# A change to a kernel

A Trainium2 kernel in raw Bass. Each change is traced through the code before it is run; then its result is given, and at the end why.

## The inputs

From the reference program:

~~~python
kernel_name = 'mk_conv_preact_d2_conv_nhwc128_r4_1607e8'
~~~

The reference program's inputs, by name, type and shape:

~~~text
x: float32 [1, 96, 96, 32]
L0_conv_mask: float32 [1, 96, 96]
L0_conv_ln_gamma: float32 [32]
L0_conv_ln_beta: float32 [32]
L0_conv_w_bias: float32 [4, 32]
L0_conv_wq: float32 [4, 32, 32]
L0_conv_wk: float32 [4, 32, 32]
L0_conv_wv: float32 [4, 32, 32]
L0_conv_wg: float32 [4, 32, 32]
L0_conv_bg: float32 [4, 32]
L0_conv_wo: float32 [32, 128]
L0_conv_bo: float32 [32]
L1_conv_mask: float32 [1, 96, 96]
L1_conv_ln_in_w: float32 [32]
L1_conv_ln_in_b: float32 [32]
L1_conv_a_g_w: float32 [32, 32]
L1_conv_a_g_b: float32 [32]
L1_conv_a_p_w: float32 [32, 32]
L1_conv_a_p_b: float32 [32]
L1_conv_b_g_w: float32 [32, 32]
L1_conv_b_g_b: float32 [32]
L1_conv_b_p_w: float32 [32, 32]
L1_conv_b_p_b: float32 [32]
L1_conv_g_w: float32 [32, 32]
L1_conv_g_b: float32 [32]
L1_conv_ln_out_w: float32 [32]
L1_conv_ln_out_b: float32 [32]
L1_conv_z_w: float32 [32, 32]
L1_conv_z_b: float32 [32]
~~~

## The kernel

This version passes the check below. Parts that the changes do not touch are left out, as marked.

~~~python
from contextlib import ExitStack
import concourse.bass as bass
from concourse import mybir
N = 96
C = 32
H = 4
HD = H * C
COPIES = 4
P = 128
TOKENS = N * N
GROUP = 4
BLOCKS = N // GROUP
GN = GROUP * N
BODY = 8
PAIRS = N // 2
SLOTS = 3
U_SLOTS = 3
GATES = 3
VALUES = 2
PW = (GATES + VALUES) * C
BANK = 512
QUADS = BLOCKS // 4
# ... lines 23 to 26 left out
FIRST_STACK = 4
# ... lines 28 to 31 left out
def triangle_kernel(nc, x, mask0, gamma0, beta0, w_bias, wq, wk, wv, wg, bg, wo, bo,
# ... lines 33 to 40 left out
    with ctx:
        def sb(name, shape, dt=f32):
            return ctx.enter_context(nc.sbuf_tensor(name, shape, dt))
        def sem(name):
            return ctx.enter_context(nc.semaphore(name))
# ... lines 46 to 53 left out
        x_stack = sb("x_stack", [P, GROUP, BLOCKS, N], f32r)
        ident = sb("ident", [P, P])
# ... lines 56 to 68 left out
        tri_in = sb("tri_in", [HD, C])
        tri_in2 = sb("tri_in2", [C, C])
# ... lines 71 to 75 left out
        norm_in = sb("norm_in", [6, C])
        norm_wide = sb("norm_wide", [6, C, GROUP])
        gb = sb("gb", [P, 6])
        rows_in = sb("rows_in", [2, PW + C])
# ... lines 80 to 84 left out
        w_all = sb("w_all", [P, 3 * HD + H + 6 + C])
# ... lines 86 to 90 left out
        members = sb("members", [P, GROUP])
        wb_diag = sb("wb_diag", [P, H, GROUP])
# ... lines 93 to 95 left out
        tri_b = sb("tri_b", [P, PW + C], f32r)
        rows_hi = sb("rows_hi", [2, PW + C], f32r)
        lo_row = sb("lo_row", [2, 1])
# ... lines 99 to 102 left out
        u_split = sb("u_split", [P, U_SLOTS, 2, GN], f32r)
        u_full = sb("u_full", [P, GN])
        u_st = sb("u_st", [P, 2, H, GROUP, N], f32r)
        pair_bias = sb("pair_bias", [N, H, N])
        bias_hi = sb("bias_hi", [P, H, N], f32r)
        bias_lo = sb("bias_lo", [P, 2, GROUP, H, N], f32r)
# ... lines 109 to 117 left out
        x_t = shared[:, 0:BLOCKS * N].rearrange("p (b j) -> p b j", j=N)
# ... lines 119 to 121 left out
        x_parts = shared[:, BLOCKS * N:3 * BLOCKS * N].rearrange("p (t b j) -> p t b j", t=2, j=N)
# ... lines 123 to 147 left out
        mask_flat = gate_sb[C:C + 2 * GROUP].rearrange("p b f c -> p (b f c)")[:, 0:BLOCKS * N].rearrange(
# ... lines 149 to 153 left out
        bias_t = gate_sb[0:GROUP * H].rearrange("p b f c -> p (b f c)")[:, 0:BLOCKS * N].rearrange(
            "p (b j) -> p b j", j=N)
        psum = ctx.enter_context(nc.psum_tensor("psum", [P, 8 * BANK], f32))
        banks = [psum[:, n * BANK:(n + 1) * BANK] for n in range(8)]
        bank_ug = banks[0]
        bank_o = banks[1]
        bank_w = banks[7]
# ... lines 161 to 166 left out
        weights2_loaded = sem("weights2_loaded")
# ... lines 168 to 171 left out
        consts_made = sem("consts_made")
# ... lines 173 to 176 left out
        scales_ready = sem("scales_ready")
        prep_mm = sem("prep_mm")
        prep_copied = sem("prep_copied")
        prep2_mm = sem("prep2_mm")
        prep2_copied = sem("prep2_copied")
        rows_split = sem("rows_split")
        mask_split = sem("mask_split")
        mask_spread = sem("mask_spread")
        res_copied = sem("res_copied")
        stacks_made = sem("stacks_made")
# ... lines 187 to 193 left out
        var_ready = sem("var_ready")
        root_ready = sem("root_ready")
# ... lines 196 to 201 left out
        tri_stack_mm = sem("tri_stack_mm")
        tri_stack_copied = sem("tri_stack_copied")
# ... lines 204 to 213 left out
        z_prep_copied = sem("z_prep_copied")
        const_gated = sem("const_gated")
        root_inverted = sem("root_inverted")
# ... lines 217 to 224 stand in the diff
        bias_spread = [sem(f"bias_spread{n}") for n in range(2)]
        bias_ready = sem("bias_ready")
        bias_copy = sem("bias_copy")
# ... lines 228 to 233 stand in the diff
        g_ready = sem("g_ready")
        scores_done = sem("scores_done")
        max_ready = sem("max_ready")
# ... lines 237 to 258 left out
        def need(eng, s, value):
            if value > 0:
                eng.wait_ge(s, value)
# ... lines 262 to 265 left out
        U_EARLY = 3
        U_BEFORE = 5
        O_AFTER, Y_AFTER = 4, 6
# ... lines 269 to 285 stand in the diff
            return 4 + q % RES_BANKS
        Z_AFTER = 5
# ... lines 288 to 294 stand in the diff
        WEIGHT_DMAS = 16 * (7 + GROUP + len(norm_rows))
        WEIGHT2_DMAS = 16 * (3 + len(tri_weights) + len(tri_biases))
        def projection_bank(n, f):
            return banks[GROUP * (n % 2) + f]
        def projections(n, at):
            first = GROUP * (n % 2)
            outs = psum[0:N, first * BANK:(first + GROUP) * BANK].rearrange("p (f x) -> p f x", f=GROUP)[:, :, 0:TRIO * PW]
            return outs.rearrange("p f (b c) -> p f b c", b=TRIO)[:, :, :, at]
        def trio(n):
            return slice(TRIO * n, TRIO * n + TRIO)
        def z_bank(q):
            return banks[4 + q] if q < 4 else banks[q - 2]
        def store(eng, f, quads):
# ... lines 308 to 313 stand in the diff
                eng.dma_start(pair_bias[:, h, :], bias_t[h * GROUP:(h + 1) * GROUP]).then_inc(bias_spread[n], 16)
        inverse = tok[:, 3].rearrange("j b f -> j (b f)").rearrange("j (f b) -> j b f", f=GROUP)
        def scale_gates(eng, q):
            at = slice(4 * q, 4 * q + 4)
            return eng.tensor_tensor(gate_sb[:, at], gate_sb[:, at], inverse[:, at].unsqueeze(3).to_broadcast([N, 4, GROUP, C]),
                                     ALU.mult)
        def add_residual(eng, q):
            at = slice(4 * q, 4 * q + 4)
            return eng.tensor_tensor(square[:, at], square[:, at], res[:, at], ALU.add)
        block = ctx.enter_context(nc.Block())
        @block.sync
        def _(sp):
            for half in range(2):
                at = slice(half * BLOCKS // 2, (half + 1) * BLOCKS // 2)
                for f in range(GROUP):
                    sp.dma_start(xt[:, at, f, :],
                                 x[0, f * BLOCKS:(f + 1) * BLOCKS][at].rearrange("b j c -> j b c")).then_inc(x_loaded[half], 16)
            for n, v in enumerate(norm_rows):
                sp.dma_start(norm_in[n:n + 1, :], row(v)).then_inc(weights_loaded, 16)
            sp.dma_start(mask1_in[:, :], mask1[0]).then_inc(weights2_loaded, 16)
            sp.dma_start(tri_in2[:, :], b_p_w).then_inc(weights2_loaded, 16)
            sp.dma_start(wz_in[:, :], z_w).then_inc(weights2_loaded, 16)
            for n, w in enumerate(tri_weights):
# ... lines 337 to 376 stand in the diff
                else:
                    sp.wait_ge(out_more, POOL_QUADS)
                for f in range(GROUP // 2):
                    store(sp, f, quads)
            sp.wait_ge(stored, 16 * len(PIECES) * GROUP)
        @block.gpsimd
        def _(pool):
            pool.memset(ident[:, :], 0.0).then_inc(ident_zeroed, 1)
            pool.wait_ge(ident_zeroed, 1)
            pool.affine_select(out=ident[:, :], in_=ident[:, :], compare_op=ALU.not_equal, fill=1.0,
# ... lines 387 to 401 left out
            for to, w in ((wk_wide, wk_in.rearrange("d h c -> d (h c)")), (wv_wide, wv_in[:, :]), (wg_wide, wg_in[:, :])):
                rows, columns = w.shape
                pool.tensor_copy(to.rearrange("p (c k) -> p c k", k=COPIES),
                                 w.unsqueeze(2).to_broadcast([rows, columns, COPIES])).then_inc(copied_fourfold, 1)
            def step_pool(k):
                if live(k - 1):
                    at = probs[:, (k - 1) % SLOTS]
                    rows = slice(2 * (k - 1) % BODY, 2 * (k - 1) % BODY + 2)
                    pool.wait_ge(rden_ready, k)
                    pool.tensor_tensor(at, at, rden[:, rows, :].unsqueeze(3).to_broadcast([N, 2, H, N]),
                                       ALU.mult).then_inc(probs_ready, 1)
# ... lines 413 to 423 stand in the diff
            pool.wait_ge(z_prep_copied, 1)
            for n in range(SETS):
                product = gate_const[:, n % 2, 0:TRIO]
                pool.wait_ge(gates_ready, 2 * n + 2)
                constant = z_const.rearrange("j (f c) -> j f c", f=GROUP)[:, None, :, :].to_broadcast([N, TRIO, GROUP, C])
# ... lines 429 to 448 left out
        def _(act):
# ... lines 450 to 464 left out
            def res_copy(q):
                act.wait_ge(raw_transposed, QUADS + q + 1)
                act.activation(res[:, 4 * q:4 * q + 4].rearrange("j b f c -> j (b f c)"), banks[res_bank(q)][0:N, :],
                               ACT.Copy).then_inc(res_copied, 1)
            def load_table(n, function):
                act.activation(table[:, n:n + 1], ident[0:1, 0:1], function)
            def norm_front(layer):
                if not layer:
                    for q in range(QUADS):
                        raw_copy(q)
                    first_weights()
# ... lines 476 to 482 stand in the diff
                    first_copies()
                if layer:
# ... lines 485 to 505 stand in the diff
                act.activation(tok[:, 2, at], tok[:, 1, at], ACT.Sqrt).then_inc(root_ready, 1)
            def zn_copy(q):
                act.wait_ge(transposed, QUADS + q + 1)
                act.activation(zn_t[:, 4 * q:4 * q + 4, :].rearrange("p b j -> p (b j)"), banks[turn_bank(q, 1)][:, 0:GN],
                               ACT.Identity, scale=w_all[:, PW:PW + 1], bias=w_all[:, PW + 1:PW + 2]).then_inc(zn_ready, 1)
            def first_weights():
                act.wait_ge(weights_loaded, WEIGHT_DMAS)
                act.activation(wq_in[:, :, :], wq_in[:, :, :], ACT.Copy, scale=float(C) ** -0.5).then_inc(wq_scaled, 1)
                act.activation(w_wide[0:H], wb_in[:, :].unsqueeze(2).to_broadcast([H, C, GROUP]), ACT.Copy)
                act.activation(norm_wide[:, :, :], norm_in[:, :].unsqueeze(2).to_broadcast([6, C, GROUP]),
                               ACT.Copy).then_inc(widened, 1)
# ... lines 517 to 522 stand in the diff
            def second_diagonals(f):
                of = members[:, f:f + 1]
                act.wait_ge(prep2_mm, 1)
                act.activation(tri_z[:, f, :], bank_w[:, 0:C], ACT.Copy, scale=of)
                if f == GROUP - 1:
# ... lines 528 to 554 stand in the diff
            def step_act(k):
                if live(k):
                    act.wait_ge(max_ready, k + 1)
                    need(act, t_done, k + 1 - SLOTS)
                    for n in range(2):
                        r = 2 * k + n
                        for h in range(H):
                            e = act.activation(probs[:, k % SLOTS, n, h], bank_s[r % 4][0:N, h * N:(h + 1) * N], ACT.Exp,
                                               bias=neg_max[:, r % BODY, h:h + 1], accum_out=den[:, r % BODY, h:h + 1])
# ... lines 564 to 568 left out
                        res_copy(q)
            def gate_of(g, p):
# ... lines 571 to 581 stand in the diff
            for k in range(STEPS):
                step_act(k)
# ... lines 584 to 590 stand in the diff
                need(act, ab_ready, n - 1)
                act.activation(gates_ab[:, n % 2], projections(n, slice(0, VALUES * C)), ACT.Sigmoid).then_inc(gates_ready, 1)
                act.activation(gate_sb[:, trio(n)].rearrange("j b f c -> j f b c"),
                               projections(n, slice(VALUES * C, GATES * C)), ACT.Sigmoid).then_inc(gates_ready, 1)
            load_table(4, ACT.Sqrt)
            for b in range(TRI_BANKS):
                act.wait_ge(deviated, b + 1)
                act.activation(squares[:, b], deviations[:, b], ACT.Square).then_inc(tri_squared, 1)
                act.activation(tri_t[:, :, b * GROUP:(b + 1) * GROUP, :].rearrange("p b h f -> p h f b"),
                               banks[4 + b % 4][0:N, 0:GN].rearrange("p (h f b) -> p h f b", h=GROUP, f=GROUP),
                               ACT.Copy).then_inc(tri_copied, 1)
            for q in range(QUADS):
# ... lines 603 to 609 stand in the diff
                act.wait_ge(z_gated, q + 1)
                for b in range(4 * q, 4 * q + 4):
                    for f in range(GROUP):
                        scaled = act.activation(square[:, b, f], square[:, b, f], ACT.Copy, scale=inverse[:, b, f:f + 1])
                scaled.then_inc(scaled_more, 1)
            for quads in PIECES:
                if quads[0]:
                    act.wait_ge(out_ready, quads[-1] + 1 - POOL_QUADS)
# ... lines 618 to 622 left out
        def _(dve):
            chain = [0]
            def link(ins):
                chain[0] += 1
                ins.then_inc(dve_chain, 1)
                dve.wait_ge(dve_chain, chain[0])
            def split(dst, hi, src, lows):
                return dve.scalar_tensor_tensor(dst, hi.bitcast(f32), lows, src, ALU.mult, ALU.add)
# ... lines 631 to 636 left out
            dve.tensor_reduce(members[:, :], ident[:, :].rearrange("p (c f) -> p f c", f=GROUP), AX.X,
                              ALU.add).then_inc(consts_made, 1)
            dve.wait_ge(consts_made, 1)
# ... lines 640 to 643 left out
            dve.tensor_scalar(averaging[:, :, :], per_channel[:, None, :].to_broadcast([P, GROUP, C]), 1.0 / TOKENS,
                              None, ALU.mult).then_inc(consts_made, 1)
            dve.tensor_tensor(centering[:, :, :], ident[:, :].rearrange("p (f c) -> p c f", f=GROUP),
                              per_member[:, None, :].to_broadcast([P, C, GROUP]), ALU.subtract).then_inc(consts_made, 1)
            dve.tensor_scalar(lo_row[:, :], ident[0:2, 1:2], -1.0, None, ALU.mult)
            link(dve.memset(ident_r[N:P, :].bitcast(f32), 0.0))
            dve.memset(ident_r[N:N + 2, :].bitcast(f32), 1.0).then_inc(consts_made, 1)
            def norm_front(layer):
# ... lines 652 to 660 left out
                dve.tensor_scalar(by_channel(1), bank_stat[:, 0:1], -1.0, None, ALU.mult).then_inc(mean_ready, 1)
                dve.wait_ge(mean_ready, layer + 1)
# ... lines 663 to 669 stand in the diff
                if not layer:
# ... lines 671 to 693 stand in the diff
                dve.scalar_tensor_tensor(z_centering.rearrange("p (c f) -> p c f", f=GROUP),
                                         members[:, None, :].to_broadcast([P, C, GROUP]), -1.0 / C,
                                         ident[:, :].rearrange("p (c f) -> p c f", f=GROUP), ALU.mult, ALU.add)
                dve.tensor_scalar(z_scaled, tri_z[:, :, :].rearrange("p f c -> p (f c)"), gb[:, 4:5], None, ALU.mult)
                dve.tensor_copy(beta_wide, gb[:, 5:6].to_broadcast([P, N])).then_inc(z_prepared, 1)
            def weight_stacks():
                dve.wait_ge(prep_copied, 1)
                link(dve.tensor_copy(w_hi[:, :], w_all[:, 0:3 * HD]))
                for n, dst in enumerate((wa_st, wv_st, wg_st)):
                    to = dst[:, :] if n else dst[:, :].rearrange("p (c h) -> p h c", h=H)
                    hi, w = (t[:, n * HD:(n + 1) * HD] for t in (w_hi, w_all))
                    if not n:
                        hi, w = (v.rearrange("p (h c) -> p h c", h=H) for v in (hi, w))
                    split(to, hi, w, lo_w[:, 0:1]).then_inc(stacks_made, 1)
# ... lines 708 to 715 left out
            def tri_statistics():
# ... lines 717 to 727 left out
                link(dve.tensor_reduce(total, sum_parts.rearrange("j h i -> j i h"), AX.X, ALU.add))
                link(dve.scalar_tensor_tensor(mean_square, total, -1.0 / C, total, ALU.mult, ALU.mult))
                dve.wait_ge(squares_added, TRI_BANKS - 2)
                dve.wait_ge(tri_squared, TRI_BANKS)
                link(dve.tensor_tensor(square_parts, square_parts, squares[:, TRI_BANKS - 1], ALU.add))
                link(dve.tensor_reduce(square_total, square_parts.rearrange("j h i -> j i h"), AX.X, ALU.add))
                link(dve.tensor_tensor(square_total, square_total, mean_square, ALU.add))
# ... lines 735 to 741 stand in the diff
                at = slice(4 * b, 4 * b + 4)
                dve.wait_ge(x_t_ready, b + 1)
                link(dve.tensor_copy(x_parts[:, 0, at, :].bitcast(f32r), x_t[:, at, :]))
# ... lines 745 to 762 stand in the diff
            link(dve.tensor_copy(bias_hi[0:N], pair_bias[:, :, :]))
# ... lines 764 to 771 stand in the diff
                first = 4 + 2 * k % 4
                scores = psum[0:N, first * BANK:(first + 2) * BANK].rearrange("p (r x) -> p r x", r=2)[:, :, 0:H * N]
# ... lines 774 to 776 left out
            def step_dve(k):
# ... lines 778 to 789 left out
                if k % 2 and U_EARLY <= g < BLOCKS:
                    dve.wait_ge(u_done, g + 1)
                    dve.wait_ge(u_lo, g)
                    dve.tensor_copy(u_full[:, :], bank_ug[:, 0:GN]).then_inc(u_copied, 1)
# ... lines 794 to 796 left out
                if k % 2 == 0 and 0 <= g < BLOCKS:
                    dve.wait_ge(pv_done, 2 * g + 2)
                    dve.wait_ge(g_ready, g + 1)
                    dve.scalar_tensor_tensor(o_sb[:, g % 2].rearrange("p i q -> p (i q)"),
                                             g_sb[:, g % 2].rearrange("p i q -> p (i q)"), 1.0, bank_o[:, 0:GN],
                                             ALU.add, ALU.mult).then_inc(o_ready, 1)
                if k % 2 == 0 and 0 <= y < BLOCKS:
# ... lines 804 to 809 stand in the diff
            dve.wait_ge(prep2_copied, 1)
            mask_rows = mask1_t[:, :].rearrange("p (f b) -> p f b", f=GROUP)
            def mask_values(n):
                dve.wait_ge(proj_done, n + 1)
                need(dve, ab_ready, n + 1 - MASKED)
                dve.tensor_tensor(masked[n % MASKED], projections(n, slice(GATES * C, PW)),
                                  mask_rows[:, :, trio(n)].unsqueeze(3).to_broadcast([N, GROUP, TRIO, VALUES * C]),
# ... lines 817 to 835 left out
        def _(pe):
            pe.wait_ge(ones_made, 1)
            def idle_products(bank, count):
                for _ in range(count):
                    pe.matmul(banks[bank][0:N, 0:PW + C], ones_r[:, :], tri_b[:, 0:PW + C], start=True, stop=True)
# ... lines 841 to 844 left out
            def to_groups(at, w, moving):
                for f in range(GROUP):
                    mm = pe.matmul(bank_w[f * C:(f + 1) * C, at], w, moving, start=True, stop=True)
                return mm
# ... lines 849 to 860 left out
            def norm_front(layer):
# ... lines 862 to 869 left out
                if layer:
                    idle_products(IDLE_BANKS[0], IDLE[1])
                else:
                    idle_products(7, IDLE_FIRST[0])
                if layer:
                    pe.wait_ge(res_copied, RES_EARLY)
                pe.wait_ge(chan_total, layer + 1)
# ... lines 877 to 882 stand in the diff
                    idle_products(IDLE_BANKS[0], IDLE[2])
                pe.wait_ge(chan_squared, layer + 1)
                pe.matmul(bank_stat[:, 1:2], mean, stat[:, QUADS + 2:QUADS + 3],
                          start=True, stop=True).then_inc(chan_mm, 1)
                if not layer:
                    more_weights()
                    idle_products(IDLE_BANKS[0], IDLE_FIRST[1])
                else:
                    idle_products(IDLE_BANKS[0], IDLE[3])
# ... lines 892 to 899 left out
                if layer:
                    pe.wait_ge(z_prepared, 1)
                    z_weights = tri_z[:, :, :].rearrange("p f c -> p (f c)")
                    pe.matmul(bank_w[:, 0:HD], z_centering, z_scaled, start=True, stop=True)
                    pe.matmul(bank_w[0:N, HD:2 * HD], ones_r[:, :],
                              tri_b[:, None, PW:PW + C].to_broadcast([P, GROUP, C]), start=True, stop=False)
                    pe.matmul(bank_w[0:N, HD:2 * HD], beta_wide, z_weights, start=False, stop=True).then_inc(z_prep_mm, 1)
                    idle_products(IDLE_BANKS[1], IDLE[4])
            def block_transposes(q, layer, read):
                if layer:
                    last = [n for n in range(q) if turn_bank(n, 1) == turn_bank(q, 1)]
                    need(pe, read, last[-1] + 1 if last else 0)
                    if q == QUADS // 2:
# ... lines 913 to 920 stand in the diff
                           by_blocks(square)[:, 4 * q + n].rearrange("p c f -> p (c f)"))
                    mm = pe.transpose(banks[turn_bank(q, layer)][:, n * N:(n + 1) * N], src, ident[0:N, 0:N])
                mm.then_inc(transposed, 1)
                if layer and q < QUADS // 2 - 1:
                    idle_products(IDLE_BANKS[2], IDLE[5])
            def first_weights():
# ... lines 927 to 929 left out
                for h in range(H):
                    fourfold(bank_w, slice(h * C, (h + 1) * C), wk_wide[:, h * HD:(h + 1) * HD], wq_in[:, h, :])
                fourfold(bank_w, slice(HD, 2 * HD), wv_wide, ident[:, :])
                fourfold(bank_w, slice(2 * HD, 3 * HD), wg_wide, ident[:, :])
            def more_weights():
                pe.wait_ge(widened, 1)
                pe.transpose(bank_w[:, 3 * HD:3 * HD + H], wide(w_wide[0:H]), ident[0:H, 0:H])
                pe.transpose(bank_w[:, 3 * HD + H:3 * HD + H + 6], wide(norm_wide[:, :, :]), ident[0:6, 0:6])
                pe.transpose(bank_w[:, 3 * HD + H + 6:W_ALL], wo_in[:, :], ident[0:C, 0:C]).then_inc(prep_mm, 1)
            def second_weights():
                pe.wait_ge(prep_copied, 1)
                pe.wait_ge(widened, 2)
                pe.transpose(bank_w[:, 0:C], wide(w_wide2), ident[0:C, 0:C])
# ... lines 943 to 969 stand in the diff
                need(pe, u_lo, min(g, U_EARLY))
                need(pe, u_copied, g - U_EARLY)
                need(pe, g_ready, g - U_EARLY)
                pe.matmul(bank_ug[:, 0:GN], wa_st[:, :], x_block(g), start=True, stop=True).then_inc(u_done, 1)
            def scores_of(r):
# ... lines 975 to 981 stand in the diff
                pe.matmul(scores, ident_r[:, :], bias_hi[:, :, :].rearrange("p h k -> p (h k)"),
                          start=False, stop=False)
                pe.matmul(scores, ident_r[:, :], bias_lo[:, p, i].rearrange("p h k -> p (h k)"),
                          start=False, stop=True).then_inc(scores_done, 1)
            def step_pe(k):
# ... lines 987 to 994 left out
                if k % 2 and U_EARLY <= g < BLOCKS:
                    if g >= FIRST_STACK:
                        pe.wait_ge(stacked_more, 16 * COPIES * ((g - FIRST_STACK) // 2 + 1))
                    u_projection(g)
                g = k // 2 - 1
                if k % 2 == 0 and 0 <= g < BLOCKS:
                    need(pe, u_copied, min(g + 1, BLOCKS - U_EARLY))
                    need(pe, g_ready, g)
                    pe.matmul(bank_ug[:, 0:GN], wg_st[:, :], x_block(g), start=True, stop=True).then_inc(g_done, 1)
# ... lines 1004 to 1015 left out
                if live(j):
# ... lines 1017 to 1020 left out
                    for n in range(2):
                        i = (2 * j + n) % GROUP
                        for h in range(H):
                            mm = pe.matmul(bank_o[h * C:(h + 1) * C, i * N:(i + 1) * N],
                                           turned[:, j % 2, n, GN + h * C:GN + (h + 1) * C],
# ... lines 1026 to 1028 left out
                if k % 2 == 0 and 0 <= y < BLOCKS:
                    if y == BLOCKS - 1:
                        idle_products(IDLE_BANKS[0], IDLE[6])
                    pe.wait_ge(o_ready, y + 1)
                    need(pe, y_added, y)
                    for i in range(GROUP):
# ... lines 1035 to 1052 stand in the diff
            norm_front(1)
            def project(n):
                need(pe, gates_ready, 2 * (n - 1))
                for f in range(GROUP):
                    pe.matmul(projection_bank(n, f)[0:N, 0:TRIO * PW], ones_r[:, :],
                              tri_b[:, None, 0:PW].to_broadcast([P, TRIO, PW]), start=True, stop=False)
                for b in range(TRIO):
                    for f in range(GROUP):
                        at = slice(f * C, (f + 1) * C)
# ... lines 1062 to 1068 stand in the diff
                pe.wait_ge(zn_ready, quads[-1] + 1)
                project(n)
            for n in range(2, SETS):
# ... lines 1072 to 1074 left out
            for b in range(TRI_BANKS):
                need(pe, tri_copied, b - 3)
# ... lines 1077 to 1116 left out
~~~

## The check

Each version is built for the chip and then run in the instruction-level simulator with its race detector on. The run must end, and the outputs must be finite and agree with the reference within bounds. A version can fail by a data race, a semaphore race, a deadlock, NaN or inf, wrong values, a read of memory that it has not written, or a refusal by the build. The simulator fills memory that was never written with NaN and refuses most reads of bytes that still belong to an earlier tile.

## Change 1, to the kernel above

~~~diff
--- before.py
+++ after.py
@@ -217,8 +217,8 @@
         transposed = sem("transposed")
         x_t_ready = sem("x_t_ready")
         parts_ready = sem("parts_ready")
-        stacked = sem("stacked")
-        stacked_first = sem("stacked_first")
+        stacked = [sem(f"stacked{n}") for n in range(2)]
+        stacked_first = [sem(f"stacked_first{n}") for n in range(2)]
         stacked_more = sem("stacked_more")
         bias_mm = sem("bias_mm")
         bias_copied = sem("bias_copied")
@@ -228,6 +228,7 @@
         u_done = sem("u_done")
         u_hi = sem("u_hi")
         u_lo = sem("u_lo")
+        staged_first = sem("staged_first")
         staged = [sem(f"staged{n}") for n in range(2)]
         u_copied = sem("u_copied")
         g_done = sem("g_done")
@@ -269,17 +270,16 @@
         STEPS = 2 * (BLOCKS - 1) + Y_AFTER + 1
         def live(k):
             return 0 <= k < PAIRS
-        def uses(g):
-            return g // 2 + 1
-        BIAS_AFTER = 3
-        PART_AFTER = 3
-        def parts(layer):
-            return (range(QUADS // 2), range(QUADS // 2, QUADS)) if layer else (range(QUADS),)
+        def staged_by(g):
+            return 16 * (STAGED * (g // 2 + 1) - (0 if g % 2 else COPIES // 2))
+        BIAS_AFTER = 2
+        def parts():
+            return range(QUADS // 2), range(QUADS // 2, QUADS)
         def d_bank(q, layer):
             return q + 1 if layer and q >= QUADS // 2 else q
         TURN_BANKS = (3, 7, 3, 7, 4, 7)
         def turn_bank(q, layer):
-            return TURN_BANKS[q] if layer else 6 + q % 2
+            return TURN_BANKS[q] if layer else q or 6
         RES_EARLY = 4
         RES_BANKS = 4
         def res_bank(q):
@@ -288,7 +288,7 @@
         W_ALL = 3 * HD + H + 6 + C
         IDLE = (32, 6, 8, 9, 2, 3, 6, 10)
         IDLE_BANKS = (2, 3, 0)
-        IDLE_FIRST = (12, 3, 24, 22, 8, 20, 4)
+        IDLE_FIRST = (12, 3, 8, 10, 8, 20, 4, 11, 7, 8)
         CONSTS = 4
         STAGED = 5
         ZEROED = 3
@@ -308,6 +308,19 @@
             at = slice(4 * quads[0], 4 * quads[-1] + 4)
             eng.dma_start(out[0, f * BLOCKS:(f + 1) * BLOCKS][at].rearrange("b j c -> j b c"),
                           square[:, at, f, :]).then_inc(stored, 16)
+        def stack(eng, k, at, blocks, done):
+            eng.dma_start(x_stack[k:P:COPIES, :, at:at + blocks, :].bitcast(f32).rearrange("c f b j -> c f (b j)"),
+                          x_parts[:, k % 2, at:at + blocks, :].rearrange("p b j -> p (b j)")).then_inc(done, 16)
+        def first_stack(eng, n):
+            eng.wait_ge(parts_ready, FIRST_STACK // 4)
+            for done, at, blocks in ((stacked, 0, 1), (stacked_first, 1, FIRST_STACK - 1)):
+                for k in (n, n + 2):
+                    stack(eng, k, at, blocks, done[n])
+        def stage_part(eng, g, t, done):
+            eng.wait_ge(u_lo if t else u_hi, g + 1)
+            for k in (2 * t, 2 * t + 1):
+                eng.dma_start(u_st[k:P:COPIES, g % 2].bitcast(f32).rearrange("c h f k -> c h (f k)"),
+                              u_split[:, g % U_SLOTS, t].bitcast(f32)).then_inc(done, 16)
         def spread_bias(eng, n):
             eng.wait_ge(bias_copied, QUADS)
             for h in range(n * H // 2, (n + 1) * H // 2):
@@ -337,40 +350,35 @@
                 sp.dma_start(tri_in[n * C:(n + 1) * C, :], w).then_inc(weights2_loaded, 16)
             for n, v in enumerate(tri_biases):
                 sp.dma_start(rows_in[:, n * C:(n + 1) * C], row(v).to_broadcast([2, C])).then_inc(weights2_loaded, 16)
-            def stack(at, blocks, done):
-                for k in range(COPIES):
-                    sp.dma_start(x_stack[k:P:COPIES, :, at:at + blocks, :].bitcast(f32).rearrange("c f b j -> c f (b j)"),
-                                 x_parts[:, k % 2, at:at + blocks, :].rearrange("p b j -> p (b j)")).then_inc(done, 16)
+            def stage_mask(g):
+                sp.dma_start(bias_lo[N:N + 2, g % 2].bitcast(f32),
+                             mask_flat[:, g:g + 1, :].to_broadcast([2 * GROUP, H, N])).then_inc(staged[g % 2], 16)
             sp.wait_ge(mask_split, 3)
             for t in range(2):
                 sp.dma_start(mask_flat[t * GROUP:(t + 1) * GROUP], mask_parts[:, t]).then_inc(mask_spread, 16)
-            sp.wait_ge(parts_ready, FIRST_STACK // 4)
-            stack(0, 1, stacked)
-            stack(1, FIRST_STACK - 1, stacked_first)
             sp.wait_ge(zeroed, ZEROED)
+            sp.wait_ge(mask_spread, 32)
+            for g in range(2):
+                stage_mask(g)
+            first_stack(sp, 0)
             def stage(g):
-                p = g % 2
-                sp.dma_start(bias_lo[N:N + 2, p].bitcast(f32),
-                             mask_flat[:, g:g + 1, :].to_broadcast([2 * GROUP, H, N])).then_inc(staged[p], 16)
-                if not g:
+                if g >= 2:
+                    stage_mask(g)
+                stage_part(sp, g, 0, staged[g % 2])
+                if g:
+                    stage_part(sp, g, 1, staged[g % 2])
+                else:
                     spread_bias(sp, 0)
-                for t, split_done in enumerate((u_hi, u_lo)):
-                    sp.wait_ge(split_done, g + 1)
-                    for k in (2 * t, 2 * t + 1):
-                        sp.dma_start(
-                            u_st[k:P:COPIES, p].bitcast(f32).rearrange("c h f k -> c h (f k)"),
-                            u_split[:, g % U_SLOTS, t].bitcast(f32)).then_inc(staged[p], 16)
-            sp.wait_ge(stacked, 16 * COPIES)
-            sp.wait_ge(mask_spread, 32)
             stage(0)
-            sp.wait_ge(parts_ready, QUADS)
             for g in range(1, BLOCKS):
                 need(sp, scores_done, GROUP * (g - 1))
                 stage(g)
                 at = g - 1 + FIRST_STACK
                 if g % 2 and at < BLOCKS:
                     need(sp, stacked_more, 16 * COPIES * (g // 2))
-                    stack(at, 2, stacked_more)
+                    sp.wait_ge(parts_ready, (at + 1) // 4 + 1)
+                    for k in range(COPIES):
+                        stack(sp, k, at, 2, stacked_more)
             for n, quads in enumerate(PIECES):
                 if quads[0]:
                     sp.wait_ge(out_ready, quads[-1] + 1 - POOL_QUADS)
@@ -413,11 +421,15 @@
                 g = (k + U_BEFORE) // 2
                 if k % 2 and U_EARLY <= g < BLOCKS:
                     pool.wait_ge(u_copied, g - U_EARLY + 1)
-                    pool.wait_ge(staged[(g - U_SLOTS) % 2], 16 * STAGED * uses(g - U_SLOTS))
+                    if g == U_SLOTS:
+                        pool.wait_ge(staged_first, 16 * COPIES // 2)
+                    pool.wait_ge(staged[(g - U_SLOTS) % 2], staged_by(g - U_SLOTS))
                     pool.tensor_copy(u_split[:, g % U_SLOTS, 0], u_full[:, :]).then_inc(u_hi, 1)
                     pool.wait_ge(u_hi, g + 1)
                     pool.tensor_tensor(u_split[:, g % U_SLOTS, 1], u_full[:, :], u_split[:, g % U_SLOTS, 0].bitcast(f32),
                                        ALU.subtract).then_inc(u_lo, 1)
+            first_stack(pool, 1)
+            stage_part(pool, 0, 1, staged_first)
             spread_bias(pool, 1)
             for k in range(STEPS):
                 step_pool(k)
@@ -476,7 +488,7 @@
                 act.wait_ge(mean_ready, layer + 1)
                 act.activation(squares_t, raw_t[layer], ACT.Square, bias=stat[:, QUADS + 1:QUADS + 2],
                                accum_out=stat[:, QUADS + 2:QUADS + 3]).then_inc(chan_squared, 1)
-                act.wait_ge(var_ready, 2 * layer + 1)
+                act.wait_ge(var_ready, 3 * layer + 1)
                 act.activation(stat[:, QUADS + 4:QUADS + 5], stat[:, QUADS + 3:QUADS + 4],
                                ACT.Sqrt).then_inc(root_ready, 1)
                 if not layer:
@@ -485,21 +497,20 @@
                     for q in range(RES_EARLY, QUADS):
                         res_copy(q)
                 for q in range(QUADS):
-                    if layer and q == QUADS // 2 + 1:
-                        token_root(parts(1)[0], 4)
+                    if q == QUADS // 2 + 1:
+                        token_root(parts()[0], 3 * layer + 2)
                     act.wait_ge(d_done, QUADS * layer + q + 1)
                     act.activation(work[:, 4 * q:4 * q + 4].rearrange("j b f c -> j (b f c)"),
                                    banks[d_bank(q, layer)][0:N, :], ACT.Square).then_inc(d_squared, 1)
                 if not layer:
-                    for f in range(GROUP):
-                        second_diagonals(f)
+                    x_t_copy(0)
                 if layer:
                     act.wait_ge(z_prep_mm, 1)
                     act.activation(z_centered, bank_w[:, 0:HD], ACT.Copy)
                     act.activation(z_const, bank_w[0:N, HD:2 * HD], ACT.Copy).then_inc(z_prep_copied, 1)
-                    for q in parts(1)[0]:
+                    for q in parts()[0]:
                         zn_copy(q)
-                token_root(parts(layer)[-1], 3 * layer + 2)
+                token_root(parts()[-1], 3 * layer + 3)
             def token_root(quads, count):
                 at = slice(4 * quads[0], 4 * quads[-1] + 4)
                 act.wait_ge(var_ready, count)
@@ -517,6 +528,11 @@
             def first_copies():
                 act.wait_ge(prep_mm, 1)
                 act.activation(w_all[:, :], bank_w[:, 0:W_ALL], ACT.Copy).then_inc(prep_copied, 1)
+                act.wait_ge(consts_made, CONSTS)
+                act.wait_ge(prep_copied, 1)
+                for f in range(GROUP):
+                    act.activation(wb_diag[:, :, f], w_all[:, 3 * HD:3 * HD + H], ACT.Copy, scale=members[:, f:f + 1])
+                act.activation(gb[:, :], w_all[:, 3 * HD + H:3 * HD + H + 6], ACT.Copy).then_inc(scales_ready, 1)
                 act.wait_ge(weights2_loaded, WEIGHT2_DMAS)
                 act.activation(w_wide2, wz_in[:, :].unsqueeze(2).to_broadcast([C, C, GROUP]),
                                ACT.Copy).then_inc(widened, 1)
@@ -528,27 +544,19 @@
                     act.activation(mask1_t[:, :], bank_w[0:N, C:C + N], ACT.Copy).then_inc(prep2_copied, 1)
             act.wait_ge(ident_made, 1)
             load_table(0, ACT.Sqrt)
+            def x_t_copy(q):
+                act.wait_ge(scales_ready, 1)
+                act.wait_ge(transposed, q + 1)
+                act.activation(x_t[:, 4 * q:4 * q + 4, :].rearrange("p b j -> p (b j)"), banks[turn_bank(q, 0)][:, 0:GN],
+                               ACT.Identity, scale=gb[:, 0:1], bias=gb[:, 1:2]).then_inc(x_t_ready, 1)
             norm_front(0)
+            for q in range(1, QUADS // 2):
+                x_t_copy(q)
             load_table(1, ACT.Exp)
-            act.wait_ge(tri_stack_mm, 1)
-            act.wait_ge(stacks_made, 3)
-            act.activation(w_all[:, 0:PW + 2], bank_w[:, 0:PW + 2], ACT.Copy).then_inc(tri_stack_copied, 1)
-            act.wait_ge(consts_made, CONSTS)
-            act.wait_ge(prep_copied, 1)
-            for f in range(GROUP):
-                act.activation(wb_diag[:, :, f], w_all[:, 3 * HD:3 * HD + H], ACT.Copy, scale=members[:, f:f + 1])
-            act.activation(gb[:, :], w_all[:, 3 * HD + H:3 * HD + H + 6], ACT.Copy).then_inc(scales_ready, 1)
-            act.wait_ge(scales_ready, 1)
-            for b in range(QUADS + BIAS_AFTER):
-                if b < QUADS:
-                    act.wait_ge(transposed, b + 1)
-                    act.activation(x_t[:, 4 * b:4 * b + 4, :].rearrange("p b j -> p (b j)"), banks[6 + b % 2][:, 0:GN],
-                                   ACT.Identity, scale=gb[:, 0:1], bias=gb[:, 1:2]).then_inc(x_t_ready, 1)
-                if b >= BIAS_AFTER:
-                    q = b - BIAS_AFTER
-                    act.wait_ge(bias_mm, q + 1)
-                    act.activation(bias_t[:, 4 * q:4 * q + 4, :].rearrange("p b j -> p (b j)"),
-                                   banks[q][0:GROUP * H, 0:GN], ACT.Copy).then_inc(bias_copied, 1)
+            def bias_copy_of(q):
+                act.wait_ge(bias_mm, q + 1)
+                act.activation(bias_t[:, 4 * q:4 * q + 4, :].rearrange("p b j -> p (b j)"),
+                               banks[turn_bank(q, 0)][0:GROUP * H, 0:GN], ACT.Copy).then_inc(bias_copied, 1)
             def high_part(g):
                 act.wait_ge(u_done, g + 1)
                 act.activation(u_split[:, g, 0], bank_ug[:, 0:GN], ACT.Copy).then_inc(u_hi, 1)
@@ -571,11 +579,24 @@
                 act.wait_ge(g_done, g + 1)
                 act.activation(g_sb[:, p].rearrange("p i q -> p (i q)"), bank_ug[:, 0:GN], ACT.Tanh,
                                scale=0.5, bias=bg_half[:, 0:1]).then_inc(g_ready, 1)
+            bias_copy_of(0)
+            bias_copy_of(1)
+            for q in range(QUADS // 2, QUADS):
+                x_t_copy(q)
+                if q < QUADS - 1:
+                    bias_copy_of(q - 1)
             high_part(0)
+            bias_copy_of(QUADS - 2)
+            bias_copy_of(QUADS - 1)
             act.activation(bg_half[:, :], bg_col[:, :], ACT.Copy, scale=0.5)
             act.activation(wo_t[:, :], w_all[:, 3 * HD + H + 6:W_ALL], ACT.Copy, scale=0.5)
             high_part(1)
             high_part(2)
+            for f in range(GROUP):
+                second_diagonals(f)
+            act.wait_ge(tri_stack_mm, 1)
+            act.wait_ge(stacks_made, 3)
+            act.activation(w_all[:, 0:PW + 2], bank_w[:, 0:PW + 2], ACT.Copy).then_inc(tri_stack_copied, 1)
             act.wait_ge(bias_ready, 1)
             act.activation(bias_lo[0:N, 1], bias_lo[0:N, 0, 0:1].bitcast(f32).to_broadcast([N, GROUP, H, N]),
                            ACT.Copy).then_inc(bias_copy, 1)
@@ -584,7 +605,7 @@
             load_table(2, ACT.Sqrt)
             norm_front(1)
             load_table(3, ACT.Sigmoid)
-            for q in parts(1)[1]:
+            for q in parts()[1]:
                 zn_copy(q)
             for n in range(SETS):
                 act.wait_ge(values_masked, n + 1)
@@ -603,7 +624,7 @@
                 act.wait_ge(block_t, q + 1)
                 act.activation(tn_t[:, 4 * q:4 * q + 4, :].rearrange("p b j -> p (b j)"), banks[q % 4][:, 0:GN],
                                ACT.Copy).then_inc(tn_ready, 1)
-            act.wait_ge(var_ready, 6)
+            act.wait_ge(var_ready, 7)
             act.activation(tok[:, 2], tok[:, 1], ACT.Sqrt).then_inc(root_ready, 1)
             act.wait_ge(root_inverted, 1)
             for q in range(POOL_QUADS):
@@ -663,7 +684,7 @@
                 dve.tensor_scalar(centered_t, raw_t[layer], by_channel(1), None, ALU.add).then_inc(chan_centered, 1)
                 dve.wait_ge(chan_mm, 2 * layer + 2)
                 dve.tensor_scalar(by_channel(3), bank_stat[:, 1:2], EPS, None, ALU.add).then_inc(var_ready, 1)
-                dve.wait_ge(root_ready, 2 * layer + 1)
+                dve.wait_ge(root_ready, 3 * layer + 1)
                 link(dve.reciprocal(by_channel(5), by_channel(4)))
                 dve.tensor_scalar(centering_r[:, :].rearrange("p (f c) -> p f c", f=GROUP),
                                   centering[:, :, :].rearrange("p c f -> p f c"), by_channel(5), None, ALU.mult).then_inc(centering_ready, 1)
@@ -671,23 +692,23 @@
                     weight_stacks()
                 else:
                     z_preparation()
-                for part, quads in enumerate(parts(layer)):
+                for part, quads in enumerate(parts()):
                     for q in quads:
                         at = slice(4 * q, 4 * q + 4)
                         dve.wait_ge(d_squared, QUADS * layer + q + 1)
                         ins = dve.tensor_reduce(tok[:, 0, at], work[:, at], AX.X, ALU.add)
                     link(ins)
-                    inverse_root(quads, 2 * layer + 2 + part)
+                    inverse_root(quads, 3 * layer + 2 + part, layer)
                     for q in quads:
                         at = slice(4 * q, 4 * q + 4)
                         to = square[:, at] if layer else by_blocks(square)[:, at].rearrange("j b c f -> j b f c")
                         dve.tensor_tensor(to, banks[d_bank(q, layer)][0:N, :].rearrange("j (b f c) -> j b f c", c=C, f=GROUP),
                                           tok[:, 3, at].unsqueeze(3).to_broadcast([N, 4, GROUP, C]), ALU.mult).then_inc(normed, 1)
-                        if not layer and q == PART_AFTER:
-                            part_input(0)
-            def inverse_root(quads, count):
+            def inverse_root(quads, count, layer):
                 at = slice(4 * quads[0], 4 * quads[-1] + 4)
                 dve.tensor_scalar(tok[:, 1, at], tok[:, 0, at], 1.0 / C, EPS, ALU.mult, ALU.add).then_inc(var_ready, 1)
+                if not layer and quads[0]:
+                    part_input(0)
                 dve.wait_ge(root_ready, count)
                 link(dve.reciprocal(tok[:, 3, at], tok[:, 2, at]))
             def z_preparation():
@@ -735,7 +756,7 @@
                 dve.tensor_scalar(tok[:, 1].rearrange("j b f -> j (b f)"), square_total, 1.0 / C, EPS,
                                   ALU.mult, ALU.add).then_inc(var_ready, 1)
                 gate_z(0).then_inc(z_gated, 1)
-                dve.wait_ge(root_ready, 6)
+                dve.wait_ge(root_ready, 7)
                 dve.reciprocal(tok[:, 3], tok[:, 2]).then_inc(root_inverted, 1)
                 dve.wait_ge(root_inverted, 1)
             def part_input(b):
@@ -745,18 +766,13 @@
                 dve.tensor_tensor(x_parts[:, 1, at, :].bitcast(f32r), x_t[:, at, :], x_parts[:, 0, at, :],
                                   ALU.subtract).then_inc(parts_ready, 1)
             norm_front(0)
-            for b in range(1, QUADS):
-                part_input(b)
-            dve.wait_ge(weights2_loaded, WEIGHT2_DMAS)
-            link(dve.tensor_copy(rows_hi[:, :], rows_in[:, :]))
-            split(tri_b[0:2, :], rows_hi[:, :], rows_in[:, :], lo_row[:, 0:1]).then_inc(rows_split, 1)
             def low_part(g):
                 dve.wait_ge(u_hi, g + 1)
                 dve.tensor_tensor(u_split[:, g, 1], bank_ug[:, 0:GN], u_split[:, g, 0].bitcast(f32),
                                   ALU.subtract).then_inc(u_lo, 1)
-            low_part(0)
-            low_part(1)
-            low_part(2)
+            for g in range(3):
+                low_part(g)
+                part_input(g + 1)
             for n in range(2):
                 dve.wait_ge(bias_spread[n], 16 * H // 2)
             dve.wait_ge(zeroed, ZEROED)
@@ -764,8 +780,9 @@
             dve.tensor_tensor(bias_lo[0:N, 0, 0], pair_bias[:, :, :], bias_hi[0:N].bitcast(f32),
                               ALU.subtract).then_inc(bias_ready, 1)
             dve.wait_ge(bias_ready, 1)
-            dve.tensor_copy(bias_lo[0:N, 0, 1:GROUP],
-                            bias_lo[0:N, 0, 0:1].bitcast(f32).to_broadcast([N, GROUP - 1, H, N])).then_inc(bias_ready, 1)
+            dve.tensor_copy(bias_lo[0:N, 0, 1:2], bias_lo[0:N, 0, 0:1].bitcast(f32)).then_inc(bias_ready, 1)
+            dve.tensor_copy(bias_lo[0:N, 0, 2:GROUP],
+                            bias_lo[0:N, 0, 0:1].bitcast(f32).to_broadcast([N, GROUP - 2, H, N])).then_inc(bias_ready, 1)
             def rows_of(k):
                 return slice(2 * k % BODY, 2 * k % BODY + 2)
             def minus_max(k):
@@ -804,6 +821,11 @@
                     dve.scalar_tensor_tensor(x_t[:, y, :], bank_o[:, GN:GN + N], bo_col[:, 0:1], input_t[:, y, :],
                                              ALU.add, ALU.add, accum_out=token_sums[:, y:y + 1]).then_inc(y_added, 1)
             minus_max(0)
+            for b in range(4, QUADS):
+                part_input(b)
+            dve.wait_ge(weights2_loaded, WEIGHT2_DMAS)
+            link(dve.tensor_copy(rows_hi[:, :], rows_in[:, :]))
+            split(tri_b[0:2, :], rows_hi[:, :], rows_in[:, :], lo_row[:, 0:1]).then_inc(rows_split, 1)
             for k in range(STEPS):
                 step_dve(k)
             norm_front(1)
@@ -877,6 +899,7 @@
                 pe.matmul(bank_stat[:, 0:1], mean, stat[:, QUADS:QUADS + 1], start=True, stop=True).then_inc(chan_mm, 1)
                 if not layer:
                     first_weights()
+                    idle_products(IDLE_BANKS[0], IDLE_FIRST[7])
                 else:
                     for q in range(RES_EARLY, QUADS):
                         res_transposes(q)
@@ -913,8 +936,6 @@
                         idle_products(turn_bank(q, 1), IDLE[7])
                     if q == 1:
                         pe.wait_ge(z_prep_copied, 1)
-                else:
-                    need(pe, read, q - 1)
                 pe.wait_ge(normed, QUADS * layer + q + 1)
                 for n in range(4):
                     src = (square[:, 4 * q + n].rearrange("p f c -> p (f c)") if layer else
@@ -943,27 +964,23 @@
                 pe.transpose(bank_w[0:N, C:C + N], mask1_in[:, :], ident[0:N, 0:N]).then_inc(prep2_mm, 1)
             pe.wait_ge(consts_made, CONSTS)
             norm_front(0)
-            second_weights()
             idle_products(6, IDLE_FIRST[2])
-            pe.wait_ge(prep2_copied, 1)
-            to_groups(slice(0, HD), tri_in[:, :], ident[:, :])
-            to_groups(slice(HD, PW), tri_in2[:, :], ident[0:C, 0:C])
-            to_groups(slice(PW, PW + 2), norm_in[:, :], ident[0:6, 2:4]).then_inc(tri_stack_mm, 1)
-            idle_products(6, IDLE_FIRST[4])
-            pe.wait_ge(tri_stack_copied, 1)
-            for b in range(QUADS + BIAS_AFTER - 1):
-                if b < QUADS:
-                    block_transposes(b, 0, x_t_ready)
-                if b < 2:
-                    idle_products(0 if b else 7, IDLE_FIRST[6])
-                q = b - BIAS_AFTER + 1
-                if q >= 0:
-                    pe.wait_ge(x_t_ready, q + 1)
-                    if not q:
-                        pe.wait_ge(scales_ready, 1)
-                    pe.matmul(banks[q][0:GROUP * H, 0:GN], wb_diag[:, :, :].rearrange("p h f -> p (h f)"),
-                              x_t[:, 4 * q:4 * q + 4, :].rearrange("p b j -> p (b j)"),
-                              start=True, stop=True).then_inc(bias_mm, 1)
+            def bias_product(q):
+                pe.wait_ge(x_t_ready, q + 1)
+                pe.matmul(banks[turn_bank(q, 0)][0:GROUP * H, 0:GN], wb_diag[:, :, :].rearrange("p h f -> p (h f)"),
+                          x_t[:, 4 * q:4 * q + 4, :].rearrange("p b j -> p (b j)"), start=True, stop=True).then_inc(bias_mm, 1)
+            for q in range(QUADS // 2):
+                block_transposes(q, 0, x_t_ready)
+            idle_products(0, IDLE_FIRST[9])
+            pe.wait_ge(scales_ready, 1)
+            for q in range(BIAS_AFTER):
+                bias_product(q)
+            idle_products(0, IDLE_FIRST[4])
+            for q in range(QUADS // 2, QUADS):
+                block_transposes(q, 0, x_t_ready)
+                if q < QUADS - 1:
+                    bias_product(q - 1)
+                    idle_products(0, IDLE_FIRST[6])
             def x_block(g):
                 return x_stack[:, :, g:g + 1, :].rearrange("p f b j -> p f (b j)")
             def u_projection(g):
@@ -975,7 +992,9 @@
                 g, i = r // GROUP, r % GROUP
                 p = g % 2
                 if i == 0:
-                    pe.wait_ge(staged[p], 16 * STAGED * uses(g))
+                    if not g:
+                        pe.wait_ge(staged_first, 16 * COPIES // 2)
+                    pe.wait_ge(staged[p], staged_by(g))
                 need(pe, exp_done, r - 3)
                 scores = bank_s[r % 4][0:N, 0:H * N]
                 pe.matmul(scores, x_stack[:, i, g, :], u_st[:, p, :, i, :], start=True, stop=False)
@@ -1035,18 +1054,31 @@
                         mm = pe.matmul(bank_o[i * C:(i + 1) * C, GN:GN + N], wo_t[:, :], o_sb[:, y % 2, i, :],
                                        start=True, stop=True)
                     mm.then_inc(y_done, 1)
-            pe.wait_ge(stacked, 16 * COPIES)
+            pe.wait_ge(stacked[0], 16 * COPIES // 2)
+            pe.wait_ge(stacked[1], 16 * COPIES // 2)
             pe.wait_ge(stacks_made, 3)
             u_projection(0)
-            pe.wait_ge(stacked_first, 16 * COPIES)
+            bias_product(QUADS - 2)
+            bias_product(QUADS - 1)
+            pe.wait_ge(stacked_first[0], 16 * COPIES // 2)
+            pe.wait_ge(stacked_first[1], 16 * COPIES // 2)
             u_projection(1)
             u_projection(2)
+            second_weights()
+            idle_products(6, IDLE_FIRST[8])
+            pe.wait_ge(prep2_copied, 1)
+            to_groups(slice(0, HD), tri_in[:, :], ident[:, :])
+            to_groups(slice(HD, PW), tri_in2[:, :], ident[0:C, 0:C])
+            to_groups(slice(PW, PW + 2), norm_in[:, :], ident[0:6, 2:4]).then_inc(tri_stack_mm, 1)
             idle_products(6, IDLE_FIRST[3])
+            pe.wait_ge(tri_stack_copied, 1)
+            pe.wait_ge(bias_copied, QUADS)
             pe.wait_ge(zeroed, ZEROED)
             pe.wait_ge(bias_ready, 1)
             scores_of(0)
             pe.wait_ge(bias_ready, 2)
             scores_of(1)
+            pe.wait_ge(bias_ready, 3)
             pe.wait_ge(bias_copy, 1)
             for k in range(STEPS):
                 step_pe(k)
@@ -1062,7 +1094,7 @@
                         mm = pe.matmul(projection_bank(n, f)[0:N, b * PW:(b + 1) * PW], zn_t[at, TRIO * n + b, :],
                                        w_all[at, 0:PW], start=False, stop=b == TRIO - 1)
                 mm.then_inc(proj_done, 1)
-            for n, quads in enumerate(parts(1)):
+            for n, quads in enumerate(parts()):
                 for q in quads:
                     block_transposes(q, 1, zn_ready)
                 pe.wait_ge(normed, QUADS + quads[-1] + 1)
~~~

### Trace

Step 1, the hunks in order.
- Semaphores: `stacked` and `stacked_first` become pairs; `staged_first` is new.
- Helpers: `staged_by` replaces `uses`; `BIAS_AFTER` 2; `parts()` has two halves for both layers; `turn_bank(q, 0)` becomes banks 6, 1, 2, 3, 4, 5.
- `IDLE_FIRST` grows to ten entries.
- `stack`, `first_stack`, `stage_part` are shared by two queues.
- sync: masks 0 and 1 are staged early, half of the first stack moves off, a `parts_ready` wait is added per later stack.
- gpsimd: other half of the first stack, low part of group 0, new waits.
- scalar: var/root counts, `x_t_copy`, `bias_copy_of`, early `wb_diag`/`gb`, late `second_diagonals` and `tri_stack` copy.
- vector: two-part layer 0, `part_input` moved, `tri_b` split moved after `minus_max(0)`, `bias_ready` to 3.
- tensor: new bias order, late `second_weights`, new waits.

Step 2, numbers. BLOCKS = 24, QUADS = 6. `parts()` gives 0..2 and 3..5. `IDLE_FIRST[9]` exists. W_ALL = 384+4+6+32 = 426, inside one bank.

Step 3, var/root counts. Layer 0 vector increments `var_ready` to 1 (channel), 2, 3 (parts). Scalar waits 1, then 2 before square q = 4, then 3. `root_ready` runs 1, 2, 3, and vector waits `3 * layer + 1` = 1, `3 * layer + 2 + part` = 2, 3. Layer 1: 4, 5, 6 on both sides. Triangle: 7 and 7. All printed waits match.

Step 4, does the layer-0 interleave lock? Vector part 0 reduces quads 0..2, increments var to 2. Scalar has squared 0..3, takes the root, squares 4 and 5, then `x_t_copy(0)` waits `scales_ready` (its own, in `first_copies`) and `transposed` 1. Tensor needs `normed` 1, produced in part 0. Vector then raises var to 3 and runs `part_input(0)`, which waits `x_t_ready` 1, already produced before scalar's `token_root(..., 3)`. No cycle.

Step 5, `first_copies`. It waits `consts_made` 4; four increments print on vector before `norm_front(0)`. `members` and `w_all` are both ready for `wb_diag`. It waits `prep_copied` on its own copy, so the same-engine read is guarded.

Step 6, PSUM banks in the transposes. `d_bank(q, 0)` = q equals `turn_bank(q, 0)` for q = 1..5. Could tensor overwrite bank q while vector normalises from it? `pe.wait_ge(normed, QUADS * layer + q + 1)` means vector's read of bank q ended, and vector itself waited on `d_squared` for scalar's read. Quad 0 uses bank 6, free after the idle products. `bias_product(q)` writes the same bank after `x_t_ready` q+1, so scalar's read is finished. The removed `need(pe, read, q - 1)` guarded alternation of two banks, which is gone.

Step 7, idle products into bank 0. They follow transposes of quad 2, which needed `normed` 3, so bank 0 is free. The one in `norm_front(0)` writes bank 2 after `chan_total` 1, which follows the raw copies.

Step 8, bias order. Tensor: products 0, 1; transpose 3, product 2; transpose 4, product 3; transpose 5; u(0); products 4, 5. Scalar: copies 0, 1; x_t 3, bias 2; x_t 4, bias 3; x_t 5; `high_part(0)`; bias 4, 5. Each product's `x_t_ready` precedes it. u(0) needs `stacked[0]` and `stacked[1]` at 32: each queue issues two DMAs. These hang on `parts_ready` 1, from `part_input(0)`. Sound.

Step 9, sync order. It waits `mask_split`, `zeroed`, `mask_spread` before its first stack. The incrementers of `zeroed` are left out; nothing printed makes them depend on a stack. Then u_hi 1, then `bias_copied` 6, reached after u(0). gpsimd waits `u_lo` 1, then `bias_copied`. Vector's `low_part(0)` needs only `u_hi` 1; `bias_spread` waits come after three low parts. No cycle.

Step 10, staged counts. `staged_by(0)` = 16·(5−2) = 48: mask 16 and two high copies 32. `staged_by(1)` = 80. `staged_by(2)` = 128 = 48+80. `staged_by(23)` = 16·60 = 960 = 12·80. Can later increments fill an earlier wait? Stage 2 follows `scores_done` 4, and those scores waited for 48, so no. The gpsimd copies count on `staged_first`, 32; the Trainium skill's DMA page warns that two DMAs in flight on one semaphore can satisfy a wait for one of them early. Slot reuse at g = 3 waits both.

Step 11, later stacks. g = 1: at 4, `parts_ready` 2. g = 5: at 8, count 3. g = 13: at 16, count 5. g = 19: at 22, count 6. Quads 4 and 5 come after `minus_max(0)`, which needs only scores 0 and 1, so sync's waits end.

Step 12, u slots. u(1) needs `u_lo` 1, so bank 0 has been read by scalar and vector. `part_input(1..3)` needs x_t 2..4, all before `high_part(0)`. No loop.

Step 13, bank 7. `second_weights` waits `prep_copied`; `to_groups` waits `prep2_copied`; scores wait `tri_stack_copied`. The overwrite of `w_all[:, 0:162]` waits `stacks_made` 3. Idle on bank 6 follows bias copy 0, because u(1) waited through `high_part(0)`.

Step 14, scores. Row 0 goes to bank 4 and row 1 to bank 5, whose last readers are bias copies 4 and 5; the new `pe.wait_ge(bias_copied, QUADS)` covers them. `bias_lo` row 1 is published at `bias_ready` 2, rows 2..3 at 3; `[N, 1, H, N]` matches its source. Score 1 waits 2, later ones 3.

Step 15, `tri_b`. The vector split writes rows 0:2 while idle products read them. `minus_max(0)` must follow the first two scores, and tensor finishes matmuls in program order, so the earlier idle reads are complete. The next printed idle product is at y = 23, after many vector increments. No tensor wait on `rows_split` prints in the rewritten stretch.

Step 16, aliases. `x_t_copy(0)` now writes `shared` before vector has surely reduced `work` for quads 3..5, and `w_wide2` now lives until after u(2). Both definitions lie in left-out lines; if either shared bytes with a new writer, a race would follow. Nothing printed shows that.

Step 17, legality. gpsimd's new DMAs are f32 to f32 within SBUF, with step in dim 0 only on the destination partition, in the form that sync used. All names exist before their calls; `uses` and `PART_AFTER` have no printed user left.

Step 18, weighing. Every printed count and bank hand-over closes. The riskiest new access is the score write into banks 4 and 5, closed by `pe.wait_ge(bias_copied, QUADS)`. The remaining doubt is hidden aliasing of `work` or `w_wide2`. The forecast is a pass.

Verdict before the run: it passes the check (chance of passing: 77 in 100).

### Result

The version passed the check. It also gave the right result on a Trainium2 chip.

## Why change 1 passed

A near version failed with a semaphore race:

~~~text
SemaphoreRace: PE (I-2480) waits for semaphore $157 stacked0 >= 32, which can be met by SP (I-87) (incremented it to 16), SP (I-88) (incremented it to 32) and also by SP (I-89) (incremented it to 48), SP (I-90) (incremented it to 64): on hardware the wait may pass after either.
~~~

From that version to this one:

~~~diff
--- before.py
+++ after.py
@@ -219,4 +219,5 @@
         parts_ready = sem("parts_ready")
         stacked = [sem(f"stacked{n}") for n in range(2)]
+        stacked_first = [sem(f"stacked_first{n}") for n in range(2)]
         stacked_more = sem("stacked_more")
         bias_mm = sem("bias_mm")
@@ -313,7 +314,7 @@
         def first_stack(eng, n):
             eng.wait_ge(parts_ready, FIRST_STACK // 4)
-            for at, blocks in ((0, 1), (1, FIRST_STACK - 1)):
+            for done, at, blocks in ((stacked, 0, 1), (stacked_first, 1, FIRST_STACK - 1)):
                 for k in (n, n + 2):
-                    stack(eng, k, at, blocks, stacked[n])
+                    stack(eng, k, at, blocks, done[n])
         def stage_part(eng, g, t, done):
             eng.wait_ge(u_lo if t else u_hi, g + 1)
@@ -1060,6 +1061,6 @@
             bias_product(QUADS - 2)
             bias_product(QUADS - 1)
-            pe.wait_ge(stacked[0], 16 * COPIES)
-            pe.wait_ge(stacked[1], 16 * COPIES)
+            pe.wait_ge(stacked_first[0], 16 * COPIES // 2)
+            pe.wait_ge(stacked_first[1], 16 * COPIES // 2)
             u_projection(1)
             u_projection(2)
~~~

The easiest place to break is the semaphore that releases `u_projection(0)`. `first_stack` issues four DMAs per queue back to back: two for block 0, then two for blocks 1 to 3. The passing loop, `for done, at, blocks in ((stacked, 0, 1), (stacked_first, 1, FIRST_STACK - 1))`, gives each pair its own semaphore. So `pe.wait_ge(stacked[0], 16 * COPIES // 2)` waits for 32 and exactly 2 x 16 can arrive. Blocks 1 to 3 are gated separately by `stacked_first[0]` and `stacked_first[1]`, also at 32, before `u_projection(1)`.

The near version sent all four DMAs to `stacked[n]`, up to 64. The message names the PE wait for `stacked0 >= 32` and SP's I-87 to I-90. Increments from I-89 and I-90 could fill it before block 0 had fully landed.

The deciding rule is in the message and in the Trainium skill's DMA page: each transfer's 16 comes from engines that finish independently, so DMAs in flight on one semaphore can satisfy a wait early. That the gpsimd half had the same fault through `stacked[1]` is likely, since it ran the same loop; the message names only SP.

The trace in hindsight. The forecast was right. Step 8 decided it in part: it counted two DMAs per queue against 32, but did not follow the second pair into `stacked_first` or ask what sharing would do. Step 10 applied that very rule, but to `staged_first`. Steps 9 and 16 rested on left-out lines: the incrementers of `zeroed` and the homes of `work` and `w_wide2`. The pass shows that the checker found no fault through them in this version. The separate chip result was right too, but does not prove each of these orders.

To carry over. When a batch of DMAs is split over two queues and its early part is awaited first, count every increment that can be in flight on the awaited semaphore. The wait is sound when it equals the total of the awaited DMAs and every other increment of that semaphore is ordered after the wait or after the awaited increments.
